# A change to a kernel

A Trainium2 kernel in raw Bass. Each change is traced through the code before it is run; then its result is given, and at the end why.

## The inputs

From the reference program:

~~~python
kernel_name = 'mk_recurrent_d2_jaxref_r8_f7e1cc'
~~~

The reference program's inputs, by name, type and shape:

~~~text
L0_attn_x: float32 [4, 256, 256]
L0_attn_Wq: float32 [256, 256]
L0_attn_Wk: float32 [256, 256]
L0_attn_Wv: float32 [256, 256]
L0_attn_Wo: float32 [256, 256]
L0_ffn_router_weight: float32 [16, 256]
L0_ffn_router_bias: float32 [16]
L0_ffn_gate_up_proj: float32 [16, 256, 512]
L0_ffn_gate_up_proj_bias: float32 [16, 512]
L0_ffn_down_proj: float32 [16, 256, 256]
L0_ffn_down_proj_bias: float32 [16, 256]
L1_attn_Wqk: float32 [256, 256]
L1_attn_bqk: float32 [256]
L1_attn_Wv: float32 [256, 256]
L1_attn_bv: float32 [256]
L1_attn_Wu: float32 [256, 256]
L1_attn_bu: float32 [256]
L1_attn_Wo: float32 [256, 256]
L1_attn_bo: float32 [256]
L1_attn_ln_g: float32 [256]
L1_attn_ln_b: float32 [256]
L1_ffn_router_w: float32 [256, 32]
L1_ffn_w_gate: float32 [32, 256, 96]
L1_ffn_w_up: float32 [32, 256, 96]
L1_ffn_w_down: float32 [32, 96, 256]
L1_ffn_ws_gate: float32 [256, 512]
L1_ffn_ws_up: float32 [256, 512]
L1_ffn_ws_down: float32 [512, 256]
~~~

## The kernel

This version passes the check below. Parts that the changes do not touch are left out, as marked.

~~~python
import concourse.bass as bass
from concourse import mybir
from contextlib import ExitStack
P = 128
D = 256
KD = D // P
TOK = 1024
NTT = TOK // P
TOPK = 4
HEADS, DH = 16, 16
BATCH, SEQ = 4, 256
HALF = 8
MASKED = 1.0e30
E0, F0 = 16, 256
E1, F1 = 32, 96
SH = 512
LIMIT, ALPHA = 7.0, 1.702
EPS = 1e-5
PARTS = 2.0 ** 15
# ... lines 20 to 26 stand in the diff
    c = np.zeros((P, C_ALL), np.float32)
    p, f = np.arange(P)[:, None], np.arange(P)[None, :]
    c[:, C_ID:C_ID + P] = p == f
    c[:, C_IOTA:C_IOTA + P] = f
    c[:, C_TOK:C_TOK + NTT] = p + P * np.arange(NTT)[None, :]
    c[:, C_MASK + P:C_MASK + 2 * P] = np.where(f > p, MASKED, 0.0)
    c[:, C_TRI:C_TRI + P] = p < f
    c[:, C_BD:C_BD + P] = p // DH == f // DH
    half = DH // 2
    freq = (np.float32(1.0) / np.float32(10000.0) ** (np.arange(half, dtype=np.float32) / np.float32(half))).astype(np.float32)
    ang = (np.arange(SEQ, dtype=np.float32)[None, :] * freq[np.arange(P) % half][:, None]).astype(np.float32)
    for w, scale in ((0, -np.float32(DH) ** -0.5), (1, np.float32(1.0))):
# ... lines 39 to 44 stand in the diff
    f32, bf16, fp16, i32, u32 = mybir.dt.float32, mybir.dt.bfloat16, mybir.dt.float16, mybir.dt.int32, mybir.dt.uint32
    ALU, ACT, AX = mybir.AluOpType, mybir.ActivationFunctionType, mybir.AxisListType
    ctx = ExitStack()
    with ctx:
        def sb(name, shape, dt=f32):
            return ctx.enter_context(nc.sbuf_tensor(name, shape, dt))
        def sem(name):
            return ctx.enter_context(nc.semaphore(name))
        xn_dram = [nc.dram_tensor(f"xn_rows{n}", (TOK, D), f32, kind="Internal").ap() for n in (0, 1)]
        ys_dram = [nc.dram_tensor(f"sorted_rows{n}", (nt * P, D), f32, kind="Internal").ap()
                   for n, nt in ((0, NT0), (1, NT1))]
        cst = sb("cst", [P, C_END])
        ident = cst[:, C_ID:C_ID + P]
        iota = cst[:, C_IOTA:C_IOTA + P]
# ... lines 59 to 64 stand in the diff
        iota_m = sb("iota_mid", [P, P, TOPK], fp16)
        iota_t = sb("iota_tiles", [P, P // 2, TOPK], fp16)
        ones_e = sb("ones_e", [P, E1])
        big = sb("experts", [P, E0 * KD * 2 * F0 + E0 * KD * D])
        GU0 = E0 * KD * 2 * F0
        GU1 = E1 * KD * 2 * F1
        dn0_sb = big[:, GU0:]
        gw = big[:, 0:4 * KD * 2 * F0].rearrange("p (s n) -> p s n", s=4)
        gu1_sb, dn1_sb = big[:, 0:GU1], big[0:F1, GU0:]
        wsgu_sb = big[:, GU1:GU1 + KD * 2 * SH].rearrange("p (k n) -> p k n", k=KD)
        off = GU1 + KD * 2 * SH
        wsdn_sb = big[:, off:off + 4 * D].rearrange("p (k n) -> p k n", k=4)
        off += 4 * D
        wo1_sb = big[:, off:off + KD * D].rearrange("p (k n) -> p k n", k=KD)
        off += KD * D
        lng_sb, bo1_sb = big[:, off:off + D], big[:, off + D:off + 2 * D]
# ... lines 81 to 86 left out
        bias_bf = sb("bias_bf", [P, 2 * F0 + D], bf16)
        gub_bf, dnb_bf = bias_bf[0:96, 0:2 * F0], bias_bf[:, 2 * F0:]
# ... lines 89 to 94 left out
        rope_cs = big[:, 14336:14336 + 4 * SEQ].rearrange("p (c w t) -> p c w t", c=2, w=2)
        wqk_halves = big[:, 12288:12288 + KD * 2 * D].rearrange("p (k w f n) -> p k w f n", k=KD, w=2, f=2)
        heads_qk = [big[:, at:at + 4096].rearrange("p (w q t) -> p w q t", w=2, q=4) for at in (4096, 8192)]
# ... lines 98 to 115 left out
        prT = [til[:, 384 * n:384 * (n + 1)] for n in range(6, 9)] + [big[:, 14336 + 384 * n:14336 + 384 * (n + 1)] for n in range(5)]
        otb = til[:, 3584:4096]
        shg = big[:, 6144:10240].rearrange("p (h m t) -> p h m t", h=2, m=4)
# ... lines 119 to 123 left out
        ohs = [a.bitcast(bf16) for a in (big[:, 15360:15616], rou[:, 0:512])]
        sl4 = rou[:, 512:1536]
        amat = rou[:, 1536:3584].bitcast(fp16).rearrange("p (i n k) -> p i n k", i=NTT, k=TOPK)
        bmat = til[:, 2048:3072].bitcast(fp16).rearrange("p (i n k) -> p i n k", i=NTT, k=TOPK)
        eqt = til[:, 3072:4096].bitcast(fp16).rearrange("p (i n k) -> p i n k", i=NTT, k=TOPK)
        fsum = rou[:, 0:2048].rearrange("p (t n) -> p t n", t=NTT)
        fsum2 = big[:, 12288:14336].rearrange("p (t n) -> p t n", t=NTT)
# ... lines 131 to 137 stand in the diff
        wt_prod = rou[:, 512:1024].rearrange("p (t k e) -> p t k e", t=NTT, k=TOPK)
        wt_full, wt_rest = (rou[:, at:at + P].rearrange("p (t e) -> p t e", t=NTT) for at in (1024, 1152))
        f1r = big[:, 10240:12288].rearrange("p (t n) -> p t n", t=NTT)
        a1r = big[:, 2048:4096].rearrange("p (t n) -> p t n", t=NTT)
        qexp = big[:, 4096:6144].rearrange("p (t n) -> p t n", t=NTT)
# ... lines 143 to 164 left out
        selc = sb("selc", [96, NT0], bf16)
        bcol = sb("bcol", [P, 4, NT0])
# ... lines 167 to 179 left out
        ps = ctx.enter_context(nc.psum_tensor("ps", [P, 8, 512], f32))
# ... lines 181 to 190 left out
        s_bsp = sem("bias_split_done")
        s_pool = sem("pool_chain")
        s_dve = sem("dve_chain")
        s_out = sem("out_stored")
        class Layer:
            def __init__(self, n):
                self.n, self.E, self.F, self.NT = n, (E0, E1)[n], (F0, F1)[n], (NT0, NT1)[n]
# ... lines 198 to 209 left out
                self.wide_done = sem(f"wide_projected{n}")
                self.wide_read = sem(f"wide_read{n}")
# ... lines 212 to 218 left out
                self.xg_full = [sem(f"gathered{n}_{j}") for j in range(4)]
                self.xgT_done = sem(f"gathered_turned{n}")
                self.xgT_ready = sem(f"xgT_ready{n}")
                self.gu_done = sem(f"gate_up_done{n}")
# ... lines 223 to 229 stand in the diff
                    self.hT_done = sem("hidden_turned")
                    self.hT_ready = sem("hT_ready")
                self.sig_ready = sem(f"sigmoid_ready{n}")
                self.h1_ready = sem(f"half_gated{n}")
# ... lines 234 to 270 left out
        def run_tiles(s, stages, rows=()):
            body = 8 if s.n else 4
            def slot4(work):
                return lambda t, j: work(t, t % 4)
            tile_stages = [(lag, every, slot4(work)) for lag, every, work in stages]
            run_steps(s.NT, body, tile_stages + (list(rows) if s.n else []))
# ... lines 277 to 282 left out
        MIXED = (("up", 0), ("up", 1), ("keys", 0), ("up", 2), ("keys", 1), ("queries", 0), ("up", 3), ("keys", 2),
                 ("queries", 1), ("up", 4), ("keys", 3), ("queries", 2), ("up", 5), ("queries", 3))
# ... lines 285 to 293 left out
        def _(sp):
            x_rows = x.rearrange("(t p) d -> p t d", p=P)
            sp.dma_start(xr[:, 0:4, :], x_rows[:, 0:4, :]).then_inc(s_x[0], 16)
            sp.dma_start(cst[:, 0:P], consts[:, 0:P]).then_inc(s_id, 16)
            sp.dma_start(xr[:, 4:8, :], x_rows[:, 4:8, :]).then_inc(s_x[1], 16)
            sp.dma_start(wqkv_sb[:, :, 3 * D:3 * D + E0], wr0).then_inc(s_wr, 16)
            sp.dma_start(cst[:, P:], consts[:, P:C_END]).then_inc(s_cst, 16)
# ... lines 301 to 303 left out
            for j in range(3):
                sp.dma_start(bias_f[32 * j:32 * j + E0, 0:2 * F0], gub0).then_inc(s_bias, 16)
                for u in range(2):
                    sp.dma_start(bias_f[32 * j + E0 * u:32 * j + E0 * (u + 1), 2 * F0:], dnb0).then_inc(s_bias, 16)
            sp.dma_start(bias_f[96:96 + E0, 2 * F0:], dnb0).then_inc(s_bias, 16)
            sp.dma_start(rope_cs.rearrange("p c w t -> p (c w t)"), consts[:, C_COS:]).then_inc(s_dn0, 16)
            for c in range(4):
                e = slice(c * 4, c * 4 + 4)
# ... lines 312 to 329 left out
            def store_tiles(s):
                rows = ys_dram[s.n].rearrange("(t p) d -> t p d", p=P)
                def store(t, j):
                    sp.wait_ge(s.y_ready, t + 1)
                    sp.dma_start(rows[t], ybuf[:, j, :]).then_inc(s.y_stored[j], 16)
                def place_heads(half, k):
# ... lines 336 to 339 left out
                for t in range(s.NT + 2):
                    if s.n == 0 and t + 4 < s.NT:
                        tile_weight(t + 4)
                    if s.n == 0 and (16 <= t < 27 or 28 <= t < 39):
                        place_heads(t // 28, t - (16, 28)[t // 28])
# ... lines 345 to 347 left out
            sp.wait_ge(s_bsp, 1)
# ... lines 349 to 353 left out
            sp.wait_ge(L[0].wide_done, NTT)
# ... lines 355 to 357 left out
            sp.wait_ge(L[0].y_done, NT0)
            def gate_up_columns(c):
                e = slice(c * 4, c * 4 + 4)
                sp.dma_start(gu1_sb.rearrange("p (e n) -> p e n", e=E1)[:, e, :], gu1[:, e, :]).then_inc(s_w1, 16)
            def down_rows(c):
                e = slice(c * 4, c * 4 + 4)
# ... lines 364 to 387 left out
        def _(po):
            chain = [0]
            def link(ins):
                chain[0] += 1
                ins.then_inc(s_pool, 1)
                po.wait_ge(s_pool, chain[0])
            def gather_tiles(s):
# ... lines 395 to 404 left out
                for t in range(4, s.NT):
                    gather(t)
                    if s.n == 0 and t == 7:
                        po.wait_ge(s.lists, 3)
                        po.wait_ge(s.wide_read, NTT)
# ... lines 410 to 417 left out
            def rotate(i):
                at = slice(i % 2 * P, (i % 2 + 1) * P)
                ct, st = (rope_cs[:, c, :, at].unsqueeze(1).broadcast_to([P, 2, 2, P]) for c in range(2))
                raw = qkT[:, i // 4, :, :, i % 4 * P:(i % 4 + 1) * P]
                po.tensor_tensor(rtmp, raw, st, ALU.mult).then_inc(s_rst, 1)
                po.wait_ge(s_rst, 2 * i + 1)
                po.tensor_tensor(raw, raw, ct, ALU.mult).then_inc(s_rst, 1)
                po.wait_ge(s_rst, 2 * i + 2)
                po.tensor_tensor(raw[:, 0, :, :], raw[:, 0, :, :], rtmp[:, 1, :, :], ALU.subtract)
                po.tensor_tensor(raw[:, 1, :, :], raw[:, 1, :, :], rtmp[:, 0, :, :], ALU.add).then_inc(s_rope, 1)
# ... lines 428 to 435 left out
            def gather_back(s):
                po.wait_ge(s.wexp_out, 2 + BATCH)
                for b in range(BATCH):
                    for r in range(2):
                        for half, rows in ((0, fsum), (1, fsum2)):
                            for i in (2 * b, 2 * b + 1):
                                k = 2 * r + half
                                ge(po, s_four[i % 2 * 2 + half], 32 * b + 16 * r)
                                po.indirect_dma_start(rows[:, i, :], None, ys_dram[s.n],
                                                      bass.IndirectOffsetOnAxis(ap=slotu[s.n][:, i * TOPK + k:i * TOPK + k + 1], axis=0),
                                                      compute_op=ALU.add if r or half else ALU.bypass).then_inc(s_four[i % 2 * 2 + half], 16)
# ... lines 447 to 449 left out
            link(po.memset(bias_f[:, :], 0.0))
            po.wait_ge(s_cst, 16)
            po.tensor_scalar(iota_m[:, :, :], iota.unsqueeze(2).broadcast_to([P, P, TOPK]), -63.5, None, ALU.add).then_inc(s_tab, 1)
            po.tensor_scalar(iota_t[:, :, :], iota[:, 0:P // 2].unsqueeze(2).broadcast_to([P, P // 2, TOPK]), float(P), None, ALU.mult).then_inc(s_tab, 1)
# ... lines 454 to 469 left out
        def _(ac):
# ... lines 471 to 476 left out
            def narrow(s, i):
                ac.wait_ge(s.nar_done, i + 1)
                to = v_rows[:, i, :] if s.n == 0 else u1r[:, i, :]
                ac.activation(to, ps[:, narrow_bank(s, i), 0:D], ACT.Copy).then_inc(s.nar_read, 1)
            def wide(s, i):
                ac.wait_ge(s.wide_done, i + 1)
                if s.n == 0:
                    ac.activation(qkT[:, i // 4, i % 4 // 2, i % 2, :], ps[:, 4 + i % 4, :], ACT.Copy).then_inc(s.wide_read, 1)
                else:
                    ac.activation(rows1[:, 0:2, i, :], ps[:, 4 + i % 4, :].rearrange("p (w n) -> p w n", w=2), ACT.Copy)\
                      .then_inc(s.wide_read, 1)
# ... lines 488 to 490 left out
            def turn_and_project(s):
                if s.n == 0:
# ... lines 493 to 498 left out
                    for i in range(NTT):
                        narrow(s, i)
                    top_exp(s)
                    wide(s, 0)
                else:
                    for i in range(4):
                        narrow(s, i)
                    for i in (6, 7):
                        turned(s, i)
                    for i in range(4, NTT):
                        narrow(s, i)
                    wide(s, 0)
                    top_exp(s)
                    wide(s, 1)
# ... lines 513 to 522 stand in the diff
                    ac.wait_ge(s_vst, (2, 8)[i // 4])
                ac.activation(vst[:, i, :, 0:DH], v_rows[:, i, :].rearrange("p (h d) -> p h d", d=DH), ACT.Copy).then_inc(s_vst, 1)
            def tiles(s):
                def turn(t, j):
                    ac.wait_ge(s.xgT_done, t + 1)
# ... lines 528 to 531 left out
                def gate(t, j):
# ... lines 533 to 542 left out
                def weigh(t, j):
# ... lines 544 to 550 left out
                    if s.n == 0 and (34 <= t < 38 or t >= NT0 - 4):
                        value_columns(t - 34 if t < 38 else t - (NT0 - 8))
                    if s.n == 0 and t == NT0 - 3:
                        ac.activation(ahead[:, :], ones_e[:, 0:1], ACT.Exp)
                def place_heads(t, j):
# ... lines 556 to 561 left out
                def bias_rows(t, j):
# ... lines 563 to 570 left out
                def row_sigmoid(i, j):
                    ac.wait_ge(s_z, i * 3 + 3)
                    if i >= 1:
                        ac.wait_ge(s_rowm, i)
                    ac.activation(rowsig, rows1[:, 1:3, bass.ds(i, 1), :].rearrange("p w o n -> p (w o) n"), ACT.Sigmoid)\
# ... lines 576 to 583 stand in the diff
            tiles(L[0])
            def probs(half):
                def work(p, j):
                    h = 2 * p + half
                    ac.wait_ge(s_mx, h * 2 + 2)
                    for tt, cols in ((0, slice(0, P)), (1, slice(P, 3 * P))):
# ... lines 590 to 625 left out
            for what, n in MIXED:
                if what == "up":
# ... lines 628 to 656 left out
        def _(pe):
            now = [pe.alloc_register(f"expert_now{j}") for j in range(4)]
            before = [pe.alloc_register(f"expert_before{j}") for j in range(4)]
            def turn(s, i):
# ... lines 661 to 677 left out
            def narrow(s, i):
                if i == 0 and s.n == 0:
                    pe.wait_ge(s_wqkv, 16)
                ge(pe, s.nar_read, i - 1)
                for k in range(KD):
# ... lines 683 to 689 stand in the diff
                    pe.wait_ge((s.lg_read, s.nar_read, s.nar_read, s_s)[i], (4, 7, 8, BATCH)[i])
                elif i < 4:
# ... lines 692 to 705 stand in the diff
                    pe.wait_ge(s_cbf, 2)
                if p == 0:
                    pe.wait_ge(s.lg_read, 2)
                cnt = mcnt[:, 0:NTT * s.E].rearrange("p (t e) -> p t e", e=s.E)
                ranks = ps[:, 3, 0:(NTT + 1) * s.E].rearrange("p (t e) -> p t e", e=s.E)
                if p == 0:
                    pe.matmul(ranks[:, 0, :], tri_bf[:, :], cnt[:, 0, :], start=True, stop=True)
                for j in (2 * p, 2 * p + 1):
                    pe.matmul(ranks[:, j + 1:, :], ones_bf[:, :], cnt[:, j, :].unsqueeze(1).broadcast_to([P, NTT - j, s.E]),
                              start=(j == 0), stop=False)
                if p == NTT // 2 - 1:
                    pe.matmul(ranks[:, 1:NTT, :], tri_bf[:, :], cnt[:, 1:, :], start=False, stop=True).then_inc(s.rank_done, 1)
            def place_weights(s, i):
                if i == 0:
                    pe.wait_ge(s.wide_read, NTT)
# ... lines 721 to 725 left out
            def tile_experts(s):
                pe.wait_ge(s.ab_ready, NTT + 1)
                pe.matmul(ps[:, 3, 384:384 + P], texcol[:, :].broadcast_to([P, P]), ident, start=True, stop=True).then_inc(s.rank_done, 1)
            def place(s, i):
                pe.wait_ge(s.ab_ready, i + 1)
                pe.wait_ge(s.b_ready, i + 1)
                for k in range(TOPK):
                    mm = pe.matmul(ps[:, 2, 0:s.NT], amat[:, i, :, k], bmat[:, i, 0:s.NT, k],
                                   start=(i == 0 and k == 0), stop=(i == NTT - 1 and k == TOPK - 1))
                if i == NTT - 1:
                    mm.then_inc(s.rank_done, 1)
            def route(s):
                if s.n == 0:
                    pe.wait_ge(s_id, 16)
                    for i in range(NTT + 1):
                        if i == 4:
                            dense(5, 5)
                        if i < NTT:
# ... lines 744 to 756 stand in the diff
                        narrow(s, i)
                    for i in (6, 7):
                        turn(s, i)
                    for i in (6, 7):
                        router(s, i)
                    narrow(s, 4)
                    for p in range(3):
                        count(s, p)
                    narrow(s, 5)
                    count(s, 3)
                    narrow(s, 6)
# ... lines 768 to 783 stand in the diff
                    pe.wait_ge(s_w1, 256)
                    pe.wait_ge(s_tab1, 80)
                gu, dn = gu1_sb, (dn0_sb, dn1_sb)[s.n]
                def experts(g, j):
# ... lines 788 to 791 left out
                def turn(t, j):
# ... lines 793 to 798 left out
                def up(t, j):
                    e = pe.snap(now[j], min_val=0, max_val=s.E - 1)
                    if t >= 2:
                        pe.wait_ge(s.u_ready if s.n == 0 else s.h_ready, t - 1)
# ... lines 803 to 810 stand in the diff
                                mm = pe.matmul(ps[:, b0, m * P:(m + 1) * P], gw[:, j, k * w + m * P:k * w + (m + 1) * P],
                                               xgT[:, j % 2, k, :], start=(k == 0), stop=(k == KD - 1))
                    else:
                        for k in range(KD):
# ... lines 815 to 817 left out
                def turn_h(t, j):
                    if t == 0:
                        pe.wait_ge(s.wide_read, NTT)
# ... lines 821 to 826 left out
                def down(t, j):
                    e = pe.snap((now if j == 0 else before)[j], min_val=0, max_val=s.E - 1)
                    if t == 0 and s.n == 0:
                        pe.wait_ge(s.wide_read, NTT)
# ... lines 831 to 842 left out
                def bias_rows(t, j):
# ... lines 844 to 848 left out
                    if t in (17, 19, 21, 23):
                        b = (t - 17) // 2
                        if b == 0:
                            pe.wait_ge(s_bias, 176)
                        pe.wait_ge(s.wexp_out, 2 + max(b - 1, 0))
                        for tt in range(2):
                            i = 2 * b + tt
# ... lines 856 to 872 stand in the diff
                if n == 0:
                    pe.wait_ge(s_heads[0], 16 * 32)
                    pe.wait_ge(L[0].xgT_ready, NT0)
                    pe.wait_ge(L[0].u_ready, NT0)
# ... lines 877 to 881 left out
                for tt, cols in ((0, slice(0, P)), (1, slice(P, 3 * P))):
                    for r in range(4):
                        rows = slice(32 * r, 32 * r + DH)
                        mm = pe.matmul(ps[:, r, cols], heads_qk[n // 8][rows, 0, n % 4, at + tt * P:at + (tt + 1) * P],
                                       heads_qk[n // 8][rows, 1, n % 4, at:at + (tt + 1) * P], start=True, stop=True)
# ... lines 887 to 904 left out
            def attend(n, j):
                if n == 0:
                    pe.wait_ge(L[0].y_ready, NT0)
# ... lines 908 to 946 left out
            def rows_ahead(turns, routers):
                def work(n, j):
                    if 0 in turns:
                        pe.wait_ge(s_mx, 4 * BATCH * HEADS // 2)
                    for i in turns:
                        turn(L[1], i)
# ... lines 953 to 1005 left out
            for what, n in MIXED:
                if what == "up":
# ... lines 1008 to 1034 left out
        def _(ve):
            chain = [0]
            def link(ins):
                chain[0] += 1
                ins.then_inc(s_dve, 1)
                ve.wait_ge(s_dve, chain[0])
            def variances(s, h):
# ... lines 1042 to 1048 left out
                ve.tensor_scalar(sd[:, 4 * h:4 * h + 4], mv[:, 4 * h:4 * h + 4, 1], EPS, None, ALU.add).then_inc(s.ve_ready, 1)
            def rows_normal(s, t0, t1, step):
                ve.wait_ge(s.sd_ready, step)
                link(ve.reciprocal(rstd[:, t0:t1], sd[:, t0:t1]))
                for i in range(t0, t1):
                    ve.tensor_scalar(xn[:, i, :], xr[:, i, :], mv[:, i, 0:1], rstd[:, i:i + 1], ALU.subtract, ALU.mult)\
                      .then_inc(s.xn_ready, 1)
            def picks(s, p):
                E = s.E
                lg = lgt[:, 0:NTT * E].rearrange("p (t e) -> p t e", e=E)
                two = slice(2 * p, 2 * p + 2)
# ... lines 1060 to 1063 left out
                if s.n == 0:
                    ve.tensor_tensor(lg[:, two, :], out_l, rb0_sb[:, :].unsqueeze(1).broadcast_to([P, 2, E]), ALU.add).then_inc(s.lg_read, 1)
# ... lines 1066 to 1074 left out
            def marks(s, p):
                E, two = s.E, slice(2 * p, 2 * p + 2)
# ... lines 1077 to 1081 left out
                with nc.allow_low_precision("zeros and ones: a token's four experts differ"):
                    link(ve.tensor_tensor(halves, ohp[:, :, 0:2, :], ohp[:, :, 2:4, :], ALU.add))
                    ve.tensor_tensor(mcnt[:, 0:NTT * E].rearrange("p (t e) -> p t e", e=E)[:, two, :],
                                     halves[:, :, 0, :], halves[:, :, 1, :], ALU.add).then_inc(s.m_ready, 1)
# ... lines 1086 to 1088 left out
            def route(s):
# ... lines 1090 to 1094 left out
                big = 1.5 * 2 ** 30
                for p in range(NTT // 2) if s.n == 0 else (2, 3):
                    choices(s, p)
                ve.tensor_tensor(wraw[:, :, :], top[:, :, 0:TOPK], top[:, :, 0:1].broadcast_to([P, NTT, TOPK]), ALU.subtract)\
                  .then_inc(s.lg_read, 1)
                ve.wait_ge(s.rank_done, 1)
                link(ve.tensor_scalar(nts[:, 0:E], ranks[:, NTT, :], 63.5, big, ALU.add, ALU.add))
                link(ve.tensor_scalar(nts[:, 0:E], nts[:, 0:E], big, None, ALU.subtract))
                link(ve.tensor_tensor_scan(enda[:, 0:E], ones_e[:, 0:E], nts[:, 0:E], 0.0, ALU.mult, ALU.add))
                link(ve.scalar_tensor_tensor(out=base[:, 0:E], in0=enda[:, 0:E], scalar=-63.5, in1=nts[:, 0:E], op0=ALU.add, op1=ALU.subtract))
                link(ve.tensor_tensor(lg, ranks[:, 0:NTT, :], base[:, 0:E].unsqueeze(1).broadcast_to([P, NTT, E]), ALU.add))
                link(ve.tensor_tensor(s4, ohv, lg.unsqueeze(2).broadcast_to([P, NTT, TOPK, E]), ALU.mult))
                link(ve.tensor_reduce(slotf[:, :], s4.rearrange("p t k e -> p (t k) e"), AX.X, ALU.add))
                link(ve.tensor_scalar(tile0[:, :], slotf[:, :], big, None, ALU.add))
                link(ve.tensor_scalar(tile16[:, :], tile0[:, :], big, None, ALU.subtract))
                if s.n == 0:
                    ve.wait_ge(s_tab, 2)
                link(ve.tensor_tensor(slot16[:, :], slotf[:, :], tile16[:, :], ALU.subtract))
                for i in range(NTT):
                    pick = slice(i * TOPK, (i + 1) * TOPK)
# ... lines 1115 to 1118 left out
                link(ve.tensor_scalar(nts[:, 0:E], enda[:, 0:E], 1.0 / P, tokid[:, 0:1], ALU.mult, ALU.is_le))
                link(ve.tensor_reduce(texcol[:, :], nts[:, 0:E], AX.X, ALU.add))
                ve.tensor_scalar(texcol[:, :], texcol[:, :], float(E - 1), None, ALU.min).then_inc(s.ab_ready, 1)
                ve.tensor_scalar(slotu[s.n][:, :], slotf[:, :], 63.5, None, ALU.add).then_inc(s_dve, 1)
# ... lines 1123 to 1127 left out
                if s.n == 0:
                    ins = ve.tensor_scalar(selc[:, :], ps[0:96, 3, 384:384 + NT], pmod[0:96, :], None, ALU.is_equal)
                ins.then_inc(s.lists, 1)
                ve.wait_ge(s.wexp_out, 1)
                link(ve.tensor_reduce(wsum[:, :], wraw[:, :, :], AX.X, ALU.add))
                link(ve.reciprocal(wsum[:, :], wsum[:, :]))
                link(ve.tensor_tensor(wtop[:, :, :], wraw[:, :, :], wsum[:, :].unsqueeze(2).broadcast_to([P, NTT, TOPK]), ALU.mult))
                weight_parts()
# ... lines 1136 to 1151 stand in the diff
                rest = tile0[:, :].rearrange("p (t k) -> p t k", k=TOPK)
                with nc.allow_low_precision("the weights in three parts of fp16, exact to fp32"):
                    link(ve.tensor_scalar(wq[:, :, 0, :], w, PARTS, None, ALU.mult))
                    link(ve.scalar_tensor_tensor(out=rest, in0=w, scalar=PARTS, in1=wq[:, :, 0, :], op0=ALU.mult, op1=ALU.subtract))
                    link(ve.tensor_copy(wq[:, :, 1, :], rest))
                    link(ve.tensor_tensor(wq[:, :, 2, :], rest, wq[:, :, 1, :], ALU.subtract))
            def bias_weights(t, j):
                chosen = ohs[0][:, 0:NTT * TOPK * E0].rearrange("p (t k e) -> p t k e", t=NTT, e=E0)
                if t == 10:
                    link(ve.tensor_tensor(wt_prod, chosen, wtop[:, :, :].unsqueeze(3).broadcast_to([P, NTT, TOPK, E0]), ALU.mult))
                    ve.tensor_copy(ident_bf, ident)
                if t == 11:
                    link(ve.tensor_reduce(wt_full, wt_prod.rearrange("p t k e -> p t e k"), AX.X, ALU.add))
                if t == 12:
                    with nc.allow_low_precision("the weights in three parts of bf16, exact to fp32"):
                        link(ve.tensor_copy(wt_parts[:, :, 0:3, 0, :], wt_full.unsqueeze(2).broadcast_to([P, NTT, 3, E0])))
                        link(ve.tensor_tensor(wt_rest, wt_full, wt_parts[:, :, 0, 0, :], ALU.subtract))
                if t == 13:
                    with nc.allow_low_precision("the weights in three parts of bf16, exact to fp32"):
                        link(ve.tensor_copy(wt_parts[:, :, 0:3, 1, :], wt_rest.unsqueeze(2).broadcast_to([P, NTT, 3, E0])))
                        ve.tensor_tensor(wt_parts[:, :, 3, :, :], wt_rest.unsqueeze(2).broadcast_to([P, NTT, 2, E0]),
                                         wt_parts[:, :, 0:2, 1, :], ALU.subtract).then_inc(L[0].ab_ready, 1)
            def weights(s):
                NT = s.NT
                def weight_columns(i):
                    ve.tensor_tensor(wbs[i][:, 0:3 * NT, :].rearrange("p (a t) k -> p a t k", a=3),
                                     eqt[:, i, 0:NT, :].unsqueeze(1).broadcast_to([P, 3, NT, TOPK]),
# ... lines 1179 to 1185 stand in the diff
                        link(ve.tensor_reduce(wtile[:, 0:NT], ps[:, 7, D:D + 3 * NT].rearrange("p (a t) -> p t a", a=3), AX.X, ALU.add))
                        ve.tensor_scalar(wtile[:, 0:NT], wtile[:, 0:NT], 1.0 / PARTS, None, ALU.mult).then_inc(s.lists, 1)
# ... lines 1188 to 1193 stand in the diff
                        gu = ps[:, 2 + j % 2, :].rearrange("p (m t) -> p m t", m=4)
                        g2, u2 = (a[:, j % 2, :].rearrange("p (m t) -> p m t", m=2) for a in (gbuf, ubuf))
                        ve.tensor_scalar(g2[:, 0, :], gu[:, 0, :], bcol[:, 0, t:t + 1], LIMIT, ALU.add, ALU.min)
                        ve.tensor_scalar(g2[:, 1, :], gu[:, 1, :], bcol[:, 1, t:t + 1], LIMIT, ALU.add, ALU.min).then_inc(s.g_ready, 1)
                        ve.tensor_scalar(u2[:, 0, :], gu[:, 2, :], bcol[:, 2, t:t + 1], LIMIT + 1.0, ALU.add, ALU.min)
                        ve.tensor_scalar(u2[:, 1, :], gu[:, 3, :], bcol[:, 3, t:t + 1], LIMIT + 1.0, ALU.add, ALU.min).then_inc(s.u_ready, 1)
                        ve.wait_ge(s.u_ready, t + 1)
                        ve.scalar_tensor_tensor(out=ubuf[:, j % 2, :], in0=ubuf[:, j % 2, :], scalar=1.0 - LIMIT, in1=gbuf[:, j % 2, :],
                                                op0=ALU.max, op1=ALU.mult).then_inc(s.h1_ready, 1)
# ... lines 1203 to 1206 left out
                        ve.tensor_tensor(hT[:, j % 2, :, :], ubuf[:, j % 2, :].rearrange("p (m t) -> p m t", m=2),
                                         sig[:, j % 2, :].rearrange("p (m t) -> p m t", m=2), ALU.mult).then_inc(s.h_ready, 1)
                    else:
                        g, u = ps[:, 2 + j % 2, 0:F], ps[:, 2 + j % 2, F:2 * F]
                        ve.wait_ge(s.sig_ready, t + 1)
                        ve.tensor_tensor(gbuf[:, j % 2, 0:F], sig[:, j % 2, 0:F], g, ALU.mult).then_inc(s.h1_ready, 1)
# ... lines 1213 to 1215 left out
                        ve.tensor_tensor(hbuf[:, j % 2, 0:F], gbuf[:, j % 2, 0:F], u, ALU.mult).then_inc(s.h_ready, 1)
# ... lines 1217 to 1222 left out
                def row_bias(w):
                    def work(i, j):
                        if i == 0 and w == 0:
                            ve.wait_ge(s_small1, 48)
                            ve.wait_ge(s.wide_read, NTT)
                            ve.wait_ge(s.nar_read, NTT)
                        row = rows1[:, w, bass.ds(i, 1), :].rearrange("p o n -> p (o n)")
                        ve.tensor_tensor(row, row, b768_sb[:, w * D:(w + 1) * D], ALU.add).then_inc(s_z, 1)
                    return work
                def row_silu(i, j):
                    ve.wait_ge(s_e, i + 1)
                    vu = rows1[:, 1:3, bass.ds(i, 1), :].rearrange("p w o n -> p (w o) n")
                    ve.tensor_tensor(vu, vu, rowsig, ALU.mult).then_inc(s_rowm, 1)
                def row_shift(i, j):
                    if i == 0:
                        ve.wait_ge(s_tab1, 80)
                    ve.wait_ge(s_rowm, i + 1)
                    ve.tensor_tensor(shift1[i // 4][:, i % 4, :], u1r[:, i, :], lnb_sb[:, :], ALU.mult).then_inc(s_rows, 1)
                def row_gain(i, j):
                    ve.wait_ge(s_rows, 2 * i + 1)
# ... lines 1243 to 1254 stand in the diff
                               (7, 8, row_gain)])
            link(ve.memset(ones_e[:, :], 1.0))
            ve.memset(ones_bf[:, :], 1.0).then_inc(s_cbf, 1)
            variances(L[0], 0)
# ... lines 1259 to 1262 left out
            ve.tensor_copy(tri_bf[:, :], cst[:, C_TRI:C_TRI + P]).then_inc(s_cbf, 1)
            route(L[0])
            tiles(L[0])
            def smallest(p, j):
                for h in (2 * p, 2 * p + 1):
# ... lines 1268 to 1270 left out
                    for tt, cols in ((0, slice(0, P)), (1, slice(P, 3 * P))):
                        ve.tensor_tensor_reduce(out=pr[h % len(pr)][:, cols], in0=ps[:, h % 4, cols], in1=maskz[:, (1 - tt) * P:2 * P],
                                                scale=1.0, scalar=3.0e38, op0=ALU.add, op1=ALU.min,
# ... lines 1274 to 1279 left out
            def scale_rows(n, j):
# ... lines 1281 to 1284 left out
                ve.tensor_tensor(ost.rearrange("p t (h d) -> p t h d", d=DH), o[:, :, :, 0:DH],
                                 rec[:, :, :].unsqueeze(3).broadcast_to([P, 2, HALF, DH]), ALU.mult).then_inc(s_on, 1)
            def row_sums(b, j):
                for c in range(4):
                    ve.wait_ge(s_four[c], 32 * (b + 1))
                rows = slice(2 * b, 2 * b + 2)
                ve.tensor_tensor(fsum[:, rows, :], fsum[:, rows, :], fsum2[:, rows, :], ALU.add).then_inc(s_sum, 1)
            def gate0(b, j):
                ve.wait_ge(s_fe, b + 1)
                ve.scalar_tensor_tensor(out=fsil, in0=ftanh, scalar=1.0, in1=fsum[:, 2 * b:2 * b + 2, :], op0=ALU.add, op1=ALU.mult).then_inc(s_sil, 1)
            def residual(b, j):
                ve.wait_ge(s_sil, b + 1)
                ve.wait_ge(s_wo, b + 1)
                ve.scalar_tensor_tensor(out=fsil, in0=fsil, scalar=0.5, in1=ps[:, 7, :].rearrange("p (t n) -> p t n", t=2),
                                        op0=ALU.mult, op1=ALU.mult).then_inc(s_s, 1)
            def add_residual(b, j):
                ve.wait_ge(s_s, b + 1)
                rows = xr[:, bass.ds(b * 2, 2), :]
                ve.tensor_tensor(rows, rows, fsil, ALU.add).then_inc(s_x1, 1)
# ... lines 1304 to 1308 left out
            def row_moments(n):
# ... lines 1310 to 1314 left out
                ve.tensor_scalar(sd[:, t0:t1], mv[:, t0:t1, 1], EPS, None, ALU.add).then_inc(L[1].ve_ready, 1)
            def rows_ahead(n):
                t0, t1 = EARLY_ROWS[n]
                ve.wait_ge(L[1].sd_ready, n + 1)
                for i in range(t0, t1):
                    ve.tensor_scalar(xn[:, i, :], xr[:, i, :], mv[:, i, 0:1], rstd[:, i:i + 1], ALU.subtract, ALU.mult)\
# ... lines 1321 to 1335 left out
            def elu(b):
                two = slice(2 * b, 2 * b + 2)
                ve.wait_ge(s_qe, b + 1)
                link(ve.tensor_scalar(qexp[:, two, :], qexp[:, two, :], 1.0, -1.0, ALU.min, ALU.add))
                ve.scalar_tensor_tensor(out=q1r[:, two, :], in0=q1r[:, two, :], scalar=0.0, in1=qexp[:, two, :],
                                        op0=ALU.max, op1=ALU.add).then_inc(s_row1, 1)
            def shared(n):
                ve.wait_ge(s_shsig, n + 1)
                ve.tensor_tensor(shg[:, n // 4, n % 4, :], shs[:, n % 2, :], ps[:, 2 + n % 2, :], ALU.mult).then_inc(s_shr, 1)
            def combine(i):
                four = fours[i % 4]
                ve.wait_ge(s_four[i % 4], 64 * (3 + i // 4))
                link(ve.tensor_tensor(four[:, 0:2, :], four[:, 0:2, :], four[:, 2:4, :], ALU.add))
                ve.tensor_tensor(f1r[:, i, :], four[:, 0, :], four[:, 1, :], ALU.add).then_inc(s_f1, 1)
            elu(0)
            elu(1)
            for what, n in MIXED:
                if what == "up":
# ... lines 1354 to 1358 left out
                elif what == "keys":
# ... lines 1360 to 1362 left out
                    ve.tensor_tensor(kvb[:, n % 2, :, :], ps[:, 6 + n % 2, 0:D].rearrange("p (g n) -> p g n", g=2),
                                     bdiag.unsqueeze(1).broadcast_to([P, 2, P]), ALU.mult).then_inc(s_kvr, 1)
# ... lines 1365 to 1373 left out
            ve.tensor_scalar(sd[:, :], mv[:, :, 1], EPS, None, ALU.add).then_inc(L[1].ve_ready, 1)
            ve.wait_ge(L[1].sd_ready, 4)
            link(ve.reciprocal(rstd[:, :], sd[:, :]))
            ve.scalar_tensor_tensor(out=nmr[:, :], in0=mv[:, :, 0], scalar=-1.0, in1=rstd[:, :], op0=ALU.mult, op1=ALU.mult)\
# ... lines 1378 to 1383 left out
            def affine_scale(i):
                ve.wait_ge(s_a1h, i + 1)
                ve.wait_ge(s_rows, 2 * i + 2)
                done["scale", i] = mark(ve.tensor_tensor(a1r[:, i, :], a1r[:, i, :], u1r[:, i, :], ALU.mult))
            def affine_shift(i):
                ve.wait_ge(s_dve, done["scale", i])
                ve.tensor_tensor(a1r[:, i, :], a1r[:, i, :], shift1[i // 4][:, i % 4, :], ALU.add).then_inc(s_a1n, 1)
            def finish_bias(i):
                ve.wait_ge(s_wo1, i + 1)
                ve.tensor_tensor(fbuf[:, i % 2, :], ps[:, i % 2, 0:D], bo1_sb, ALU.add).then_inc(s_s1, 1)
            def finish_gate(i):
                ve.wait_ge(s_s1, i + 1)
                ve.wait_ge(L[1].fsig_ready, i + 1)
                ve.tensor_tensor(fbuf[:, i % 2, :], fbuf[:, i % 2, :], fsig[:, i % 4, :], ALU.mult).then_inc(s_gate1, 1)
            def finish_add(i):
                ve.wait_ge(s_gate1, i + 1)
                ve.tensor_tensor(xr[:, i, :], xr[:, i, :], fbuf[:, i % 2, :], ALU.add).then_inc(L[1].g_done, 1)
# ... lines 1401 to 1407 left out
            for i in range(NTT + 2):
                if i < NTT:
                    ve.wait_ge(s_sdn, i + 1)
                    ve.wait_ge(s_f1, i + 1)
                    ve.tensor_tensor(f1r[:, i, :], f1r[:, i, :], ps[:, 4 + i % 2, 0:D], ALU.add).then_inc(L[1].f_ready, 1)
# ... lines 1413 to 1419 left out
def kernel(**inputs):
    import numpy as np
    import concourse.bacc as bacc
    from concourse.bass_utils import run_bass_kernel_spmd
    a = {k: np.asarray(v) for k, v in inputs.items()}
    def rows(w):
        return np.ascontiguousarray(w.reshape(-1, P, w.shape[-1]).transpose(1, 0, 2))
    def experts(w):
        e, h, n = w.shape
        p = min(h, P)
        return np.ascontiguousarray(w.reshape(e, h // p, p, n).transpose(2, 0, 1, 3).reshape(p, e, -1))
    def apart(w):
        return np.concatenate([w[..., ::2], w[..., 1::2]], axis=-1)
    arrays = dict(
        x=a["L0_attn_x"].reshape(TOK, D),
        consts=constants(),
        wqkv0=rows(np.concatenate([a["L0_attn_Wq"].T, a["L0_attn_Wk"].T, a["L0_attn_Wv"].T], axis=1)),
        wo0=rows(a["L0_attn_Wo"].T),
        wr0=rows(a["L0_ffn_router_weight"].T),
# ... lines 1439 to 1441 left out
        gu0=experts(apart(a["L0_ffn_gate_up_proj"])),
        dn0=experts(a["L0_ffn_down_proj"]),
        wqvu1=rows(np.concatenate([a["L1_attn_Wqk"], a["L1_attn_Wv"], a["L1_attn_Wu"]], axis=1)),
        b768=np.concatenate([a["L1_attn_bqk"], a["L1_attn_bv"], a["L1_attn_bu"]]).reshape(1, 3 * D),
        wo1=rows(a["L1_attn_Wo"]),
        lnrow=np.stack([a["L1_attn_ln_g"], a["L1_attn_ln_b"]]),
        bo1=a["L1_attn_bo"].reshape(1, D),
        wr1=rows(a["L1_ffn_router_w"]),
        gu1=experts(np.concatenate([a["L1_ffn_w_gate"], a["L1_ffn_w_up"]], axis=-1)),
        dn1=experts(a["L1_ffn_w_down"]),
        wsgu=rows(np.concatenate([a["L1_ffn_ws_gate"], a["L1_ffn_ws_up"]], axis=1)),
        wsdn=rows(a["L1_ffn_ws_down"]),
    )
    arrays = {k: np.ascontiguousarray(v) for k, v in arrays.items()}
# ... lines 1456 to 1461 left out
~~~

## The check

Each version is built for the chip and then run in the instruction-level simulator with its race detector on. The run must end, and the outputs must be finite and agree with the reference within bounds. A version can fail by a data race, a semaphore race, a deadlock, NaN or inf, wrong values, a read of memory that it has not written, or a refusal by the build. The simulator fills memory that was never written with NaN and refuses most reads of bytes that still belong to an earlier tile.

## Change 1, to the kernel above

~~~diff
--- before.py
+++ after.py
@@ -20,7 +20,7 @@
 def tiles_needed(experts):
     return TOK * TOPK // P + experts - 1
 NT0, NT1 = tiles_needed(E0), tiles_needed(E1)
-C_ID, C_IOTA, C_TOK, C_MASK, C_TRI, C_BD, C_PMOD, C_END = (0, 128, 256, 264, 520, 648, 776, 777)
+C_ID, C_IOTA, C_TOK, C_MASK, C_TRI, C_BD, C_PMOD, C_PART, C_END = (0, 128, 256, 264, 520, 648, 776, 777, 778)
 C_COS, C_SIN, C_ALL = C_END, C_END + 2 * SEQ, C_END + 4 * SEQ
 def constants():
     import numpy as np
@@ -39,6 +39,7 @@
         c[:, C_COS + w * SEQ:C_COS + (w + 1) * SEQ] = np.cos(ang) * scale
         c[:, C_SIN + w * SEQ:C_SIN + (w + 1) * SEQ] = np.sin(ang) * scale
     c[:, C_PMOD:C_PMOD + 1] = p % 32
+    c[:, C_PART:C_PART + 1] = np.where((p >= 32) & (p < 96), -1.0, 0.0)
     return c
 def build_program(nc, x, consts, wqkv0, wo0, wr0, rb0, gub0, dnb0, gu0, dn0,
                   wqvu1, b768, wo1, lnrow, bo1, wr1, gu1, dn1, wsgu, wsdn, out):
@@ -59,6 +60,7 @@
         tokid = cst[:, C_TOK:C_TOK + NTT]
         bdiag = cst[:, C_BD:C_BD + P]
         pmod = cst[:, C_PMOD:C_PMOD + 1]
+        part = cst[:, C_PART:C_PART + 1]
         maskz = cst[:, C_MASK:C_MASK + 2 * P]
         tri_bf = sb("tri_bf", [P, P], bf16)
         ones_bf = sb("ones_bf", [P, P], bf16)
@@ -131,7 +133,7 @@
         fours = [(rou, big)[n // 2][:, n % 2 * 1024:(n % 2 + 1) * 1024].rearrange("p (k n) -> p k n", k=TOPK) for n in range(4)]
         ftanh, fsil, oTs = (rou[:, at:at + 512].rearrange("p (t n) -> p t n", t=2) for at in (2048, 2560, 3072))
         rtmp = rou[:, 3072:3584].rearrange("p (f w t) -> p f w t", f=2, w=2)
-        bias_f, bias_p = big[:, 4096:4864], big[:, 4864:5248].bitcast(bf16)
+        bias_f = big[:, 4096:4864]
         wt_parts = big[:, 15616:16128].bitcast(bf16).rearrange("p (t g u e) -> p t g u e", t=NTT, g=4, u=2)
         ident_bf = big[:, 16128:16192].bitcast(bf16)
         wt_turned = rou[:, 0:512].bitcast(bf16)
@@ -223,7 +225,6 @@
                 if n == 0:
                     self.w_full = [sem(f"gate_up_weights_{j}") for j in range(4)]
                     self.bcol_done = sem("bias_columns_picked")
-                    self.bcol_ready = sem("bias_columns_ready")
                     self.g_ready = sem("gate_ready")
                     self.u_ready = sem("up_ready")
                 else:
@@ -513,10 +514,10 @@
                 for i in range(NTT):
                     ac.wait_ge(s.eq_ready, i + 1)
                     ac.activation(bmat[:, i, 0:s.NT, :], eqt[:, i, 0:s.NT, :], ACT.Copy, scale=tokid[:, i:i + 1]).then_inc(s.b_ready, 1)
-                    if i in (1, 3, 5):
-                        wide(s, i // 2 + 1 + s.n)
+                    if i in ((3,), (1, 3, 5))[s.n]:
+                        wide(s, (1, i // 2 + 2)[s.n])
                 ac.activation(ahead[:, :], ones_e[:, 0:1], ACT.Sigmoid)
-                for i in range(4 + s.n, NTT):
+                for i in (range(2, NTT - 1), range(5, NTT))[s.n]:
                     wide(s, i)
             def value_columns(i):
                 if i % 4 == 0:
@@ -576,8 +577,11 @@
                       .then_inc(s_e, 1)
                 if s.n == 1:
                     ac.wait_ge(s.xn_stored, 16 * NTT)
+                def last_wide(t, j):
+                    if t == 0:
+                        wide(s, NTT - 1)
                 if s.n == 0:
-                    run_tiles(s, [(0, 1, turn), (4, 1, weigh), (1, 1, gate), (1, 1, place_heads), (2, 1, bias_rows)])
+                    run_tiles(s, [(0, 1, turn), (0, 1, last_wide), (4, 1, weigh), (1, 1, gate), (1, 1, place_heads), (2, 1, bias_rows)])
                 else:
                     run_tiles(s, [(0, 1, turn), (4, 1, weigh), (1, 1, gate)], [(3, 8, row_sigmoid)])
             turn_and_project(L[0])
@@ -683,7 +687,7 @@
                     mm = pe.matmul(ps[:, narrow_bank(s, i), 0:D], s.xnT[:, k, i * P:(i + 1) * P],
                                    wqkv_sb[:, k, 2 * D:3 * D], start=(k == 0), stop=(k == KD - 1))
                 mm.then_inc(s.nar_done, 1)
-            def wide(s, i):
+            def wide(s, i, parts=range(KD)):
                 if i == 0 and s.n == 0:
                     pe.wait_ge(s_pool, 3)
                 if s.n == 1 and i < 4:
@@ -692,14 +696,15 @@
                     pe.wait_ge((s.nar_read, s.nar_read, s.lg_read, s.lg_read)[i], (7, 8, 3, 4)[i])
                 else:
                     pe.wait_ge(s.wide_read, i - 3)
-                for k in range(KD):
+                for k in parts:
                     if s.n == 0:
                         mm = pe.matmul(ps[:, 4 + i % 4, :], wqk_halves[:, k, i % 2, i % 4 // 2, :], s.xnT[:, k, i // 4 * 512:(i // 4 + 1) * 512],
                                        start=(k == 0), stop=(k == KD - 1))
                     else:
                         mm = pe.matmul(ps[:, 4 + i % 4, :], s.xnT[:, k, i * P:(i + 1) * P], wqkv_sb[:, k, 0:2 * D],
                                        start=(k == 0), stop=(k == KD - 1))
-                mm.then_inc(s.wide_done, 1)
+                if KD - 1 in parts:
+                    mm.then_inc(s.wide_done, 1)
             def count(s, p):
                 pe.wait_ge(s.m_ready, p + 1)
                 if p == 0:
@@ -744,13 +749,14 @@
                             turn(s, i)
                         if i >= 1:
                             router(s, i - 1)
-                    for i in range(4):
-                        narrow(s, i)
-                    for p in range(3):
-                        count(s, p)
-                    narrow(s, 4)
+                    narrow(s, 0)
+                    narrow(s, 1)
+                    count(s, 0)
+                    count(s, 1)
+                    narrow(s, 2)
+                    count(s, 2)
                     count(s, 3)
-                    for i in range(5, NTT):
+                    for i in range(3, NTT):
                         narrow(s, i)
                 else:
                     for i in range(4):
@@ -768,16 +774,27 @@
                     narrow(s, 7)
                 if s.n == 0:
                     wide(s, 0)
+                    for i in (0, 1, 2):
+                        place(s, i)
+                    wide(s, 1)
+                    for i in (3, 4, 5, 6):
+                        place(s, i)
+                    wide(s, 2, (0,))
+                    place(s, 7)
+                    tile_experts(s)
+                    wide(s, 2, (1,))
+                    for i in (3, 4, 5, 6):
+                        wide(s, i)
                 else:
                     wide(s, 0)
                     wide(s, 1)
-                for i in range(4):
-                    wide(s, i + 1 + s.n)
-                    place(s, 2 * i)
-                    place(s, 2 * i + 1)
-                tile_experts(s)
-                for i in range(5 + s.n, NTT):
-                    wide(s, i)
+                    for i in range(4):
+                        wide(s, i + 2)
+                        place(s, 2 * i)
+                        place(s, 2 * i + 1)
+                    tile_experts(s)
+                    wide(s, 6)
+                    wide(s, 7)
             def tiles(s):
                 pe.wait_ge(s.lists, 2)
                 if s.n == 1:
@@ -803,8 +820,6 @@
                     b0, w = 2 + j % 2, 2 * s.F
                     pe.wait_ge(s.xgT_ready, t + 1)
                     if s.n == 0:
-                        if t == 1:
-                            pe.wait_ge(s.bcol_ready, 1)
                         pe.wait_ge(s.w_full[j], (t + (4 - j)) * 4)
                         for m in range(4):
                             for k in range(KD):
@@ -856,17 +871,21 @@
                             mm = pe.matmul(ps[:, 5 - b % 2, tt * D:(tt + 1) * D], wt_turned[:, i * P:(i + 1) * P], dnb_bf, start=True, stop=True)
                         mm.then_inc(s.rank_done, 1)
                 def weights(t, j):
-                    for i in (((0, 1, 2), (3, 4, 5), (6, 7), ()), ((0, 1, 2), (3, 4), (5, 6), (7,)))[s.n][t] if t < 4 else ():
+                    for i in (((0, 1, 2), (3, 4), (5, 6, 7), ()), ((0, 1, 2), (3, 4), (5, 6), (7,)))[s.n][t] if t < 4 else ():
                         place_weights(s, i)
+                def begin(t, j):
+                    if t == 0:
+                        wide(s, NTT - 1)
+                    if t == 1:
+                        pe.wait_ge(s_bsp, 1)
+                        for m in range(4):
+                            mm = pe.matmul(ps[:, 0, D + m * NT0:D + (m + 1) * NT0], gub_bf[:, m * P:(m + 1) * P], selc[:, :], start=True, stop=True)
+                        mm.then_inc(s.bcol_done, 1)
                 if s.n == 0:
-                    pe.wait_ge(s_bsp, 1)
-                    for m in range(4):
-                        mm = pe.matmul(ps[:, 3, m * NT0:(m + 1) * NT0], gub_bf[:, m * P:(m + 1) * P], selc[:, :], start=True, stop=True)
-                    mm.then_inc(s.bcol_done, 1)
                     def first_heads(t, j):
                         if t == NT0 - 1:
                             scores(0, 0)
-                    run_tiles(s, [(1, 1, up), (0, 1, turn), (0, 4, experts), (1, 1, weights), (1, 1, bias_rows), (3, 1, first_heads), (3, 1, down)])
+                    run_tiles(s, [(1, 1, up), (0, 1, turn), (0, 4, experts), (0, 1, begin), (1, 1, weights), (1, 1, bias_rows), (3, 1, first_heads), (3, 1, down)])
                 else:
                     run_tiles(s, [(0, 1, turn), (0, 1, weights), (1, 1, up), (0, 4, experts), (2, 1, turn_h), (3, 1, down)])
             def scores(n, j):
@@ -1136,16 +1155,10 @@
             def bias_parts():
                 ve.wait_ge(s_bias, 160)
                 with nc.allow_low_precision("the biases in three parts of bf16, exact to fp32"):
-                    for j in range(3):
-                        rows = slice(32 * j, 32 * j + 32)
-                        if j < 2:
-                            link(ve.tensor_copy(bias_p[:, :], bias_f[:, :]))
-                            if j == 0:
-                                ve.tensor_copy(bias_bf[96:P, :], bias_p[96:P, :])
-                            ve.tensor_copy(bias_bf[rows, :], bias_p[rows, :])
-                            link(ve.tensor_tensor(bias_f[:, :], bias_f[:, :], bias_p[:, :], ALU.subtract))
-                        else:
-                            link(ve.tensor_copy(bias_bf[rows, :], bias_f[rows, :]))
+                    link(ve.tensor_copy(bias_bf[:, :], bias_f[:, :]))
+                    link(ve.scalar_tensor_tensor(out=bias_f[:, :], in0=bias_bf[:, :], scalar=part, in1=bias_f[:, :], op0=ALU.mult, op1=ALU.add))
+                    link(ve.tensor_copy(bias_bf[:, :], bias_f[:, :]))
+                    link(ve.tensor_tensor(bias_bf[64:96, :], bias_f[64:96, :], bias_bf[64:96, :], ALU.subtract))
                 ve.engine_nop().then_inc(s_bsp, 1)
             def weight_parts():
                 w = wtop[:, :, :]
@@ -1179,7 +1192,7 @@
                                      wq[:, i, :, :].unsqueeze(2).broadcast_to([P, 3, NT, TOPK]),
                                      ALU.mult).then_inc(s.ab_ready, 1)
                 def work(t, j):
-                    for i in ((range(NTT), ()), (range(6), (6, 7)))[s.n][t] if t < 2 else ():
+                    for i in ((range(5), (5, 6, 7)), (range(6), (6, 7)))[s.n][t] if t < 2 else ():
                         weight_columns(i)
                     if t == 3:
                         ve.wait_ge(s.rank_done, 3 + NTT)
@@ -1188,6 +1201,12 @@
                 return work
             def tiles(s):
                 F = s.F
+                def bias_columns(t, j):
+                    if t == 0:
+                        ve.wait_ge(s.bcol_done, 1)
+                        picked = ps[:, 0, D:D + 4 * NT0].rearrange("p (m t) -> p m t", m=4)
+                        ve.tensor_copy(bcol[:, 0:2, :], picked[:, 0:2, :])
+                        link(ve.tensor_scalar(bcol[:, 2:4, :], picked[:, 2:4, :], 1.0, None, ALU.add))
                 def gate(t, j):
                     ve.wait_ge(s.gu_done, t + 1)
                     if s.n == 0:
@@ -1243,12 +1262,7 @@
                     ve.tensor_tensor(u1r[:, i, :], u1r[:, i, :], lng_sb, ALU.mult).then_inc(s_rows, 1)
                 if s.n == 0:
                     bias_parts()
-                    ve.wait_ge(s.bcol_done, 1)
-                    picked = ps[:, 3, 0:4 * NT0].rearrange("p (m t) -> p m t", m=4)
-                    ve.tensor_copy(bcol[:, 0:2, :], picked[:, 0:2, :])
-                    link(ve.tensor_scalar(bcol[:, 2:4, :], picked[:, 2:4, :], 1.0, None, ALU.add))
-                    ve.engine_nop().then_inc(s.bcol_ready, 1)
-                    run_tiles(s, [(0, 1, weights(s)), (1, 1, gate), (0, 1, bias_weights)])
+                    run_tiles(s, [(1, 1, bias_columns), (1, 1, gate), (0, 1, weights(s)), (0, 1, bias_weights)])
                 else:
                     run_tiles(s, [(0, 1, weights(s)), (2, 1, turned), (1, 1, gate)],
                               [(0, 8, row_bias(0)), (1, 8, row_bias(1)), (2, 8, row_bias(2)), (5, 8, row_silu), (6, 8, row_shift),
~~~

### Trace

**1. Inventory, in diff order.**
- Constants: `C_PART` at 777, `C_END` 778, `part` = -1 on partitions 32..95 and 0 elsewhere.
- `bias_p` is gone; `bias_f` stays at big[4096:4864].
- Semaphore `bcol_ready` is gone.
- ACT: layer 0 copies wide(1) at i=3, then 2..6 after the loop; wide(7) moves to `last_wide`, after turn(0).
- PE `wide` takes `parts`. Layer 0 interleaves narrow with count and wide with place, and splits wide(2) around place(7) and tile_experts.
- PE `up` loses its wait at t=1. Place-weights groups become (0,1,2),(3,4),(5,6,7). `begin` issues wide(7) at t=0 and the bias matmuls at t=1, into bank 0 columns 256..443 instead of bank 3.
- VE: `bias_parts` is rewritten, weight columns split 5+3, `bias_columns` becomes a stage with lag 1, and weights moves behind gate.

**2. Constants.** Do the rope tables still line up? `C_COS = C_END` moves both the host fill and the DMA source `consts[:, C_COS:]`. `cst` is [P, C_END], filled by `consts[:, P:C_END]`, so column 777 arrives under `s_cst`. VE already copies `cst[:, C_TRI...]` into tri_bf before route, and bias_parts follows later on that engine. The four bytes of growth per partition are negligible.

**3. Bias values.** Let b be the bias, h = bf16(b), m = bf16(b-h).
- First copy: every row of bias_bf is h.
- STT: `part*h + b` gives b on rows 0..31 and 96..127, and b-h on rows 32..95.
- Second copy: rows 0..31 h, 32..63 m, 64..95 m, 96..127 h.
- Last op on rows 64..95: (b-h)-m.

The old code gave h, m, b-h-m, h, so the contents agree. All four are linked, which closes each same-engine read after write; the last is in place with identical patterns. Both inputs start in one quadrant (0, then 64), the scalar is [P,1] fp32 in SBUF, and the low-precision block surrounds them. `s_bias` 160 = 10 DMAs of 16. The memset of bias_f leaves no undefined row for h. `s_bsp` follows the last link, so SP cannot overwrite bias_f early.

**4. Narrow and count.** Can count(0) placed after narrow(1) block? It waits `m_ready` 1, `s_cbf` 2 and `lg_read` 2. Those come from VE, fed by routers issued earlier; the printed choices do not wait for narrow. ACT narrow waits only `nar_done`. PE then does count 1, narrow 2, count 2 and 3, narrow 3..7. Counts stay in order 0..3 in bank 3, with start only in count(0), so the sum is unchanged. wide(0) waits nar_read 7 and wide(1) waits 8, both reached after narrow 7.

**5. Wide and place.** PE: wide 0, place 0,1,2, wide 1, place 3..6, half of wide 2, place 7, tile_experts, second half, wide 3..6. ACT: wide 0, b 0..3, wide 1, b 4..7, wide 2..6. place(2) needs b_ready 3, supplied before ACT waits for wide_done 2. place(7) needs b_ready 8; ACT after wide(1) waits only eq_ready. tile_experts needs ab_ready 9 from VE. wide(4), (5), (6) need wide_read 1, 2, 3. No cycle appears.

Does the split of wide(2) spoil accumulation? Its group lies in bank 6; the matmuls between are in banks 2 and 3. The Trainium skill's PSUM page says start clears bits only in the written bank's quadrants, so the partial sum survives. The increment comes once, with k=1. The repeated wait lg_read 3 is already met.

**6. Last wide.** PE step 0: turn(0), experts(0), then wide(7), waiting wide_read 4. ACT step 0: turn(0), then wide(7), waiting wide_done 8. up(0) comes only in step 1, so SP's `wait_ge(L[0].wide_done, NTT)` cannot starve it even if tile weights follow that wait. The Pool's wait for wide_read 8 sits at t=7, while turn(0) uses gather 0. place_weights(0) and down(0) both wait wide_read 8, which protects bank 7.

One exposure: ACT turn(0) now writes xgT before wide(7) reads xnT. Whether those buffers share bytes is in omitted lines; no printed line shows that they do.

**7. Bias-column handshake.** PE step 1: up(0), turn(1), begin(1) with `s_bsp`, four matmuls, `bcol_done`; then weights(0). VE step 0: columns 0..4. VE step 1: bias_columns waits bcol_done, then gate(0), then columns 5,6,7. PE step 2: up(1) without a u_ready wait, then place 3,4, available from VE step 0. PE step 3: up(2) waits u_ready 1, given by gate(0); place 5,6,7 waits for VE step 1. VE at t=3 waits rank_done 3+8=11, reached in PE step 3. No cycle. The last columns end at 256+4*47 = 444, within 512. selc was written before lists 2, and bcol is linked before gate(0), the same shape as before.

**8. Removed wait.** `bcol_ready` kept up(1) off bank 3 while VE read the picks there. The picks now lie in bank 0, so up(1) in bank 3 no longer overlaps them. What uses bank 0? The PE turn body is omitted. scores(0,0) takes banks 0..3 after waiting `xgT_ready` NT0 and `u_ready` NT0, which suggests turns occupy banks 0 and 1. turn(0) in bank 0 has been read before begin(1), since up(0) waits xgT_ready 1.

Could turn(2) write bank 0, columns 0..255, while VE reads columns 256..443? No printed wait orders PE step 2 after bias_columns. The bytes would be disjoint, but the PSUM page calls a same-bank, same-quadrant overlap of two engines a collision. The omitted turn lines decide its bank and waits. A similar layout stands in bank 7, where place_weights uses `D:D+3*NT` beside what seem to be down's columns; that is no proof. This stays open as the main risk. Later scores overwrite bank 0 long after the picks.

**9. Weight order.** Does gate(0) before columns 5..7 disturb their sources? eqt and wq are not written by the printed gate lines. `wbs` placement is omitted. All eight columns still get one `ab_ready` increment each, in order.

**10. Weighing.** Values, counts and queue orders check out. The riskiest new access is VE's read of bank 0 at columns D..D+188. Its producer is closed by `ve.wait_ge(s.bcol_done, 1)` and its byte range keeps it apart from 0:D; a bank-level overlap with turn(2) is possible but rests on unseen lines. The forecast is a pass, with a data race as the main alternative.

Verdict before the run: it passes the check (chance of passing: 64 in 100).

### Result

The version failed with a data race.

~~~text
PsumBankConflict: PSUM bank conflict (core 0): PE WRITE(ps) and the earlier DVE READ(ps) both use PSUM bank 0, partitions 0-31, and nothing orders them: the earlier instruction is DVE instruction #116 and engine PE is only synchronized with DVE instructions through #112.
Prior Instruction I-9021 : DVE TensorScalarPtr out=[dt.float32@bcol_set+94:[[188, 128], [1, 94]]] in=[dt.float32@ps_set+350:[[4096, 128], [1, 94]], 1] op0=AluOpType.add reverse0=False op1=AluOpType.bypass reverse1=False apply_transpose=False is_tensor_scalar_addr=False is_scalar_tensor_tensor=False is_tensor_tensor_scan=False negate_second_output=False  update:S[dve_chain]++1
Current Instruction I-3412 :  PE Matmult wait:S[xgT_ready0]>=1 out=[dt.float32@ps_set:[[4096, 128], [1, 128]]] in=[dt.float32@cst_set:[[778, 128], [1, 128]], dt.float32@til_set+512:[[5120, 128], [1, 128]]] start_tensor_calc=True stop_tensor_calc=True is_transpose=True tile_size=(128, 128) tile_position=(0, 0) 
~~~

## Trying a fix

Step 8 of the trace found this: `turn(2)` on PE, waiting for `xgT_ready0` 1, writes bank 0 while DVE #116, `bias_columns`' add from column 350, may still read it; PE knows DVE through #112. Restoring `bcol_ready` and its wait in `up(1)`, which precedes `turn(2)`, supplies the order.

~~~diff
--- before.py
+++ after.py
@@ -226,4 +226,5 @@
                     self.w_full = [sem(f"gate_up_weights_{j}") for j in range(4)]
                     self.bcol_done = sem("bias_columns_picked")
+                    self.bcol_ready = sem("bias_columns_ready")
                     self.g_ready = sem("gate_ready")
                     self.u_ready = sem("up_ready")
@@ -821,4 +822,6 @@
                     pe.wait_ge(s.xgT_ready, t + 1)
                     if s.n == 0:
+                        if t == 1:
+                            pe.wait_ge(s.bcol_ready, 1)
                         pe.wait_ge(s.w_full[j], (t + (4 - j)) * 4)
                         for m in range(4):
@@ -1208,4 +1211,5 @@
                         ve.tensor_copy(bcol[:, 0:2, :], picked[:, 0:2, :])
                         link(ve.tensor_scalar(bcol[:, 2:4, :], picked[:, 2:4, :], 1.0, None, ALU.add))
+                        ve.engine_nop().then_inc(s.bcol_ready, 1)
                 def gate(t, j):
                     ve.wait_ge(s.gu_done, t + 1)
~~~

The nop follows the linked second read, so `bcol_ready` 1 puts both reads before `up(1)` and every later PE write to bank 0. No cycle arises: `begin(1)` raises `bcol_done` in PE step 1, and `bias_columns` stands first in DVE step 1, after weight columns that need nothing from PE step 2. The semaphore existed before the change. The remaining risk is a later fault that this one hid, such as the reordered gate and weight stages. Chance of passing: 85 in 100.

The patched version produced NaN or inf.

~~~text
NonfiniteError: til has 1212 nan elements, 1.6788563829787235%
~~~

### A second try, on top of the first

The bank conflict is gone; another fault that it hid now shows. 1212 NaN at 1.67886 per cent means 72192 elements, 128 × 564, and 564 = 3 × 47 × 4: the broadcast `eqt[:, i, 0:NT, :]` that `weight_columns` reads. `eqt` lies in til[3072:4096]. Dividing by the broadcast's 3 leaves 404 of 24064, near the one in 64 expected where fp32 words are read as fp16. Change 1 moved `weights(s)` behind `gate`, so `gate(0)` runs before columns 5, 6, 7; its buffers likely share those bytes, their placement being left out. Before, all eight columns preceded every gate. A repair can finish them before `gate(0)`. Moving the stage between `bias_columns` and `gate` does so and keeps the 5+3 split, with the last three still after `bcol_done`.

~~~diff
--- before.py
+++ after.py
@@ -1267,5 +1267,5 @@
                 if s.n == 0:
                     bias_parts()
-                    run_tiles(s, [(1, 1, bias_columns), (1, 1, gate), (0, 1, weights(s)), (0, 1, bias_weights)])
+                    run_tiles(s, [(1, 1, bias_columns), (0, 1, weights(s)), (1, 1, gate), (0, 1, bias_weights)])
                 else:
                     run_tiles(s, [(0, 1, weights(s)), (2, 1, turned), (1, 1, gate)],
~~~

Columns 5 to 7 now read `eqt` before any gate writes, as in the passing kernel. `weights` at t=3 again precedes `gate(2)`; it waits `rank_done` 11, reached in PE step 3, whose `up(2)` needs only `u_ready` 1 from `gate(0)` in DVE step 1, so no cycle forms. `ab_ready` counts are unchanged. The risk is a left-out alias that makes another moved stage wrong. Chance of passing: 86 in 100.

The patched version passed the check.

The run confirms that both reported faults are gone, though no chip ran it. The first hunk ran alone and removed the conflict; the second was not run without the first. The conflict is cured by a real wait, the NaN by the order. It gives up two parts of the change: PE waits on DVE again before `up(1)`, though of `up(1)` and `turn(2)` only `turn(2)` writes bank 0, and columns 5 to 7 no longer follow `gate(0)`. That the gate's buffers share bytes with `eqt` remains a guess at left-out lines, which the pass supports.

## Why change 1 failed

The Trainium skill's PSUM page measures a TensorE write against a VectorE read in one bank and quadrant as `PSUM_COLLISION`, the read mostly returning wrong data, even at disjoint columns. On a chip the fault would show if the two overlap in time (not run). Before the change the picks lay in bank 3, and `bcol_ready` held `up(1)` back.

The second rule is about shared bytes: a buffer may be reused only after its last reader. Queue order on DVE, together with `gate(0)`'s wait for `u_ready` 1, gave that while all eight weight columns ran in step 0. The fault took two edits together: the 5+3 split put columns 5 to 7 in step 1, where `gate(0)` runs, and the move put `weights(s)` behind `gate`, so the same queue order likely put the overwrite ahead of the read.

The trace in hindsight. Step 8 found the place: "Could turn(2) write bank 0, columns 0..255, while VE reads columns 256..443?" It then left the question open, and step 10 forecast a pass although it called a bank-level overlap possible.

The bodies of the turns are left out, so their bank could not be read directly. The printed code still pointed one way. `scores(0, 0)` writes banks 0 to 3 after waiting for `xgT_ready` and `u_ready`, and `up` uses `2 + j % 2`, which suggests banks 0 and 1 for the turns. The diff removes `bcol_ready` and adds no other semaphore from DVE to PE, and the first printed PE wait behind the picks is `u_ready` 1 in `up(2)`, one step after `turn(2)`. The comparison with bank 7 closed nothing.

Step 9 asked whether `gate(0)` disturbs the sources of columns 5 to 7 and set it aside: "eqt and wq are not written by the printed gate lines." The printed lines name `gbuf` and `ubuf`, whose places are left out, while `eqt` is itself a view of `til`, a tensor cut into many views. Other names do not show other bytes, so this belonged among the open risks; step 10 left it out, and its "Values, counts and queue orders check out" was false, as the NaN of the first patched run shows. The patched version restores the kernel's order of weight columns and gate, and passes.

To carry over. When a PSUM result moves to a bank that another pipeline stage keeps rewriting, find the first later write to that bank by another engine and the wait that puts it after the read. Disjoint columns do not help, because the rule goes by bank and quadrant. When stages of one engine change places, or part of their work moves to another step, check which buffers share bytes, and that each reader still stands before the writer.
